# A change to a kernel

A Trainium2 kernel in raw Bass. Each change is traced through the code before it is run; then its result is given, and at the end why.

## The inputs

From the reference program:

~~~python
kernel_name = 'mk_sandwich_d2_jaxref_r8_f2eb36'
~~~

The reference program's inputs, by name, type and shape:

~~~text
L0_attn_hidden: float32 [8, 512, 128]
L0_attn_Wk: float32 [32, 128]
L0_attn_Wv: float32 [32, 128]
L0_attn_Wq: float32 [32, 128]
L0_attn_Wo: float32 [128, 32]
L0_attn_ckw: float32 [32, 4]
L0_attn_ckb: float32 [32]
L0_attn_cvw: float32 [32, 4]
L0_attn_cvb: float32 [32]
L0_attn_cqw: float32 [32, 4]
L0_attn_cqb: float32 [32]
L0_attn_mW1: float32 [32, 32]
L0_attn_mW2: float32 [32, 32]
L0_attn_aW: float32 [32, 128]
L0_attn_ab: float32 [32]
L0_attn_eW: float32 [32, 128]
L0_attn_eb: float32 [32]
L0_attn_tW: float32 [32, 128]
L0_attn_tb: float32 [32]
L0_attn_norm_g: float32 [128]
L0_attn_gW: float32 [128, 128]
L0_attn_gb: float32 [128]
L0_ffn_gate_w: float32 [8, 128]
L0_ffn_beta: float32 [8]
L0_ffn_gate_proj_w: float32 [8, 128, 256]
L0_ffn_up_proj_w: float32 [8, 128, 256]
L0_ffn_down_proj_w: float32 [8, 256, 128]
L0_ffn_shared_gate_w: float32 [1, 128, 256]
L0_ffn_shared_up_w: float32 [1, 128, 256]
L0_ffn_shared_down_w: float32 [1, 256, 128]
L1_attn_gamma: float32 [128]
L1_attn_beta: float32 [128]
L1_attn_W_in: float32 [256, 128]
L1_attn_conv_w: float32 [128, 1, 3]
L1_attn_W_x: float32 [32, 128]
L1_attn_W_dt: float32 [128, 128]
L1_attn_b_dt: float32 [128]
L1_attn_A_log: float32 [128, 16]
L1_attn_D_param: float32 [128]
L1_attn_W_out: float32 [128, 128]
L1_ffn_ln_gamma: float32 [128]
L1_ffn_ln_beta: float32 [128]
L1_ffn_router_w: float32 [8, 128]
L1_ffn_gate_up_w: float32 [8, 512, 128]
L1_ffn_down_w: float32 [8, 128, 256]
~~~

## The kernel

This version passes the check below. Parts that the changes do not touch are left out, as marked.

~~~python
from contextlib import ExitStack, contextmanager
import numpy as np
import concourse.bass as bass
from concourse import mybir
F32 = mybir.dt.float32
BF16 = mybir.dt.bfloat16
I32 = mybir.dt.int32
ALU = mybir.AluOpType
ACT = mybir.ActivationFunctionType
AX = mybir.AxisListType.X
P = 128
BATCH, SEQ, H = 8, 512, 128
# ... lines 13 to 15 left out
GROUPS, B4 = 2, 4
D = 32
CHUNK = 64
CHUNKS = SEQ // CHUNK
# ... lines 20 to 26 left out
PARTS = [
    ("proj", 6 * D), ("gate", H), ("gate_b", H), ("norm_g", H), ("wo", B4 * H),
    ("conv_w", 12), ("conv_b", 3), ("bias3", 3), ("mem", 2 * D),
# ... lines 30 to 32 left out
    ("ident", P), ("quad", P), ("neg_i", CHUNK), ("mean_bd", P), ("mean_sel", B4 * 64),
# ... lines 34 to 36 left out
AT = {}
# ... lines 38 to 42 left out
class Count:
    def __init__(self):
        self.base, self.k = 0, 0
    def one(self):
        self.k += 1
        return 1
    @property
    def now(self):
        return self.base + self.k
    @contextmanager
    def loop(self, eng, n, per):
        start = self.now
        with eng.Fori(0, n) as i:
            self.base, self.k = start + i * per, 0
# ... lines 57 to 63 stand in the diff
    with ctx:
        def sb(name, shape, dt=F32):
            return ctx.enter_context(nc.sbuf_tensor(name, shape, dt))
        def sem(name):
            return ctx.enter_context(nc.semaphore(name))
        xres = sb("xres", [P, TILES, H])
        pk = sb("pk", [P, PACKED])
        def par(name, a=0, b=None):
            at, width = AT[name]
            return pk[:, at + a:at + (width if b is None else b)]
# ... lines 74 to 78 left out
        def carve(name, shape, dt=F32):
            n = int(np.prod(shape[1:])) // (2 if dt == BF16 else 1)
            a = scratch[:, carved[0]:carved[0] + n]
            carved[0] += n
            assert carved[0] <= SCRATCH, (name, carved[0])
            if dt != F32:
                a = a.bitcast(dt)
            axes = " ".join(f"a{k}" for k in range(1, len(shape)))
            if len(shape) == 2:
                return a
            return a.rearrange(f"p ({axes}) -> p {axes}", **{f"a{k}": shape[k] for k in range(1, len(shape))})
        ident, quad = par("ident"), par("quad")
# ... lines 91 to 99 left out
        bank = ctx.enter_context(nc.psum_tensor("bank", [P, 8, 512], F32))
        S = {}
        def sg(name):
            if name not in S:
                S[name] = sem(name)
# ... lines 105 to 110 stand in the diff
            s = st[:, lo:hi, :]
            nc.vector.tensor_tensor(lnt[:, 0, 0:n], s[:, :, 1], s[:, :, 4], ALU.add).then_inc(v_step, cv.one())
            nc.vector.tensor_tensor(lnt[:, 1, 0:n], s[:, :, 1], s[:, :, 4], ALU.subtract).then_inc(v_step, cv.one())
            nc.vector.tensor_tensor(lnt[:, 2, 0:n], s[:, :, 2], s[:, :, 5], ALU.add).then_inc(v_step, cv.one())
            v.wait_ge(v_step, cv.now)
# ... lines 116 to 119 left out
            v.wait_ge(v_step, cv.now)
            if twice:
                nc.vector.tensor_tensor(var[:, lo:hi], lnt[:, 1, 0:n], lnt[:, 2, 0:n], ALU.add).then_inc(v_step, cv.one())
                v.wait_ge(v_step, cv.now)
# ... lines 124 to 163 left out
        def prep_gpsimd(pool):
            nc.gpsimd.memset(zeros[:, :], 0.0).then_inc(sg("zeros_ready"), 1)
            nc.gpsimd.memset(pow_c[:, :], -0.5).then_inc(p_step, cp.one())
            pool.wait_ge(p_step, cp.now)
            rsqrts(0, 16)
            rsqrts(16, 32)
        def prep_vector(v):
            v.sem_inc(sg("gt_free"), 1)
            v.sem_inc(sg("pre_free"), 1)
# ... lines 173 to 176 left out
            for g in range(GROUPS):
# ... lines 178 to 180 left out
                v.wait_ge(v_step, cv.now)
                moments(v, g * 16, g * 16 + 16)
            v.wait_ge(sg("rstd_ready"), 2)
            with cv.loop(v, GROUPS, 9) as g:
                def gate_add(b4):
                    v.wait_ge(sg("gt_done"), g * B4 + b4 + 1)
                    nc.vector.tensor_tensor(
                        gate_t[:, bass.ds(g * 16 + b4 * TPB, TPB), :],
                        bank[:, GB, :].rearrange("p (j c) -> p j c", j=TPB),
                        gb_n[:, None, :].broadcast_to([P, TPB, H]), ALU.add).then_inc(sg("gt_free"), 1)
                for b4 in range(B4):
                    v.wait_ge(sg("xn_free"), g * B4 + b4 + 1)
                    for j in range(TPB):
                        t = g * 16 + b4 * TPB + j
                        i = nc.vector.tensor_scalar(xn[:, b4 % 2, j, :], xres[:, t, :], mean[:, bass.ds(t, 1)],
                                                    rstd[:, bass.ds(t, 1)], ALU.subtract, ALU.mult)
                    i.then_inc(sg("xn_ready"), 1)
                    if b4 >= 1:
                        gate_add(b4 - 1)
                gate_add(B4 - 1)
                v.wait_ge(sg("pre_ready"), g + 1)
                for tap in range(4):
                    for kind in range(3):
                        src = pre[:, kind, tap:tap + SEQ]
                        dst = kvq[:, kind, g, :]
                        w = par("conv_w", kind * 4 + tap, kind * 4 + tap + 1)
                        if tap == 0:
                            i = nc.vector.tensor_scalar(dst, src, w, par("conv_b", kind, kind + 1), ALU.mult, ALU.add)
                        else:
                            i = nc.vector.scalar_tensor_tensor(dst, src, w, dst, ALU.mult, ALU.add)
                        if tap < 3:
                            i.then_inc(v_step, cv.one())
                    if tap < 3:
                        v.wait_ge(v_step, cv.now)
# ... lines 215 to 219 left out
            starts = lambda a: a.rearrange("p (c t) -> p c t", t=CHUNK)[:, :, 0:1]
# ... lines 221 to 228 left out
            v.wait_ge(v_step, cv.now)
            nc.vector.tensor_copy(starts(tmp(2)), starts(tmp(0))).then_inc(v_step, cv.one())
            nc.vector.tensor_copy(starts(tmp(3)), starts(tmp(1))).then_inc(v_step, cv.one())
            v.wait_ge(v_step, cv.now)
            nc.vector.memset(starts(tmp(0)), 0.0).then_inc(v_step, cv.one())
            nc.vector.memset(starts(tmp(1)), 0.0).then_inc(v_step, cv.one())
            v.wait_ge(v_step, cv.now)
            nc.vector.tensor_tensor_scan(flat(e_st), tmp(0), tmp(2), 0.0, ALU.mult, ALU.add).then_inc(v_step, cv.one())
            nc.vector.tensor_tensor_scan(flat(w_st), tmp(1), tmp(3), 0.0, ALU.mult, ALU.add).then_inc(v_step, cv.one())
            v.wait_ge(v_step, cv.now)
            nc.vector.tensor_tensor_scan(flat(b_st), tmp(1), flat(e_st), 0.0, ALU.mult, ALU.add).then_inc(v_step, cv.one())
            v.wait_ge(v_step, cv.now)
# ... lines 241 to 244 left out
            v.wait_ge(v_step, cv.now)
            v.sem_inc(sg("bank_free"), 1)
# ... lines 247 to 249 left out
            nc.vector.scalar_tensor_tensor(
                yco.rearrange("p (c t) -> p c t", t=CHUNK),
                bank[:, 4:8, :].rearrange("p b n -> p (b n)").rearrange("p (c t) -> p c t", t=CHUNK), 0.1,
                par("neg_i")[:, None, :].broadcast_to([P, 4 * CHUNKS, CHUNK]),
                ALU.mult, ALU.mult).then_inc(v_step, cv.one())
            v.wait_ge(v_step, cv.now)
            nc.vector.tensor_tensor_scan(xco, eta_c, yco, 0.0, ALU.mult, ALU.add).then_inc(v_step, cv.one())
            v.wait_ge(v_step, cv.now)
            nc.vector.tensor_tensor_scan(yco, keep_c, xco, 0.0, ALU.mult, ALU.add).then_inc(sg("coef_ready"), 1)
        def prep_tensor(pe):
            pe.sem_inc(sg("xn_free"), 2)
            pe.sem_inc(sg("xT_free"), 2)
            pe.wait_ge(sg("packed_in"), 16)
            pe.wait_ge(sg("gw_ready"), 1)
            with pe.Fori(0, GROUPS) as g:
                for b4 in range(B4):
                    u = g * B4 + b4
                    pe.wait_ge(sg("xn_ready"), u + 1)
                    for j in range(TPB):
                        i = nc.tensor.transpose(bank[:, TB, j * P:(j + 1) * P], xn[:, b4 % 2, j, :], ident)
# ... lines 270 to 272 left out
                    for j in range(TPB):
                        i = nc.tensor.matmul(bank[:, GB, j * H:(j + 1) * H], xT[:, b4 % 2, j * P:(j + 1) * P],
                                             gw_n[:, :], start=True, stop=True)
                    i.then_inc(sg("gt_done"), 1)
                    if b4 == 0:
                        pe.wait_ge(sg("kinds_free"), g + 1)
                    for kind in range(6):
                        i = nc.tensor.matmul(bank[D * b4:D * b4 + D, 2 + kind, :], par("proj", kind * D, kind * D + D),
                                             xT[:, b4 % 2, :], start=True, stop=True)
# ... lines 282 to 284 left out
            for k, s in enumerate((sge, sga)):
# ... lines 286 to 288 left out
            def spread(s, at):
                for b4 in range(B4):
                    for g in range(GROUPS):
                        i = nc.tensor.matmul(bank[64 * g:64 * g + 64, at + b4, :], par("mean_sel", b4 * 64, b4 * 64 + 64),
# ... lines 293 to 300 left out
        def prep_scalar(act):
            act.sem_inc(sg("kinds_free"), 1)
# ... lines 303 to 305 left out
            for n in range(2):
                for h in range(HALVES):
                    act.dma_start(rows_d[n][h].rearrange("(s p) c -> p s c", p=P),
                                  zeros[:, None, :].broadcast_to([P, HALF_SLOTS, H])).then_inc(sg("zeroed"), 16)
            act.wait_ge(sg("packed_in"), 16)
            act.wait_ge(sg("pre_zero"), 1)
            with act.Fori(0, GROUPS) as g:
                for b4 in range(B4):
                    u = g * B4 + b4
                    act.wait_ge(sg("xn_free"), u + 3)
                    act.wait_ge(sg("xT_free"), u + 1)
                    nc.scalar.activation(xT[:, b4 % 2, :], bank[:, TB, :], ACT.Identity).then_inc(sg("xT_ready"), 1)
                act.wait_ge(sg("xT_free"), g * B4 + B4 + 2)
                act.wait_ge(sg("pre_free"), g + 1)
                for kind in range(3):
                    i = nc.scalar.activation(pre[:, kind, 3:3 + SEQ], bank[:, 2 + kind, :], ACT.Identity)
                i.then_inc(sg("pre_ready"), 1)
                nc.scalar.activation(sga[:, g, :], bank[:, 5, :], ACT.Sigmoid, bias=par("bias3", 0, 1))
                nc.scalar.activation(sge[:, g, :], bank[:, 6, :], ACT.Sigmoid, bias=par("bias3", 1, 2))
                nc.scalar.activation(tabs[:, g, :], bank[:, 7, :], ACT.Abs, bias=par("bias3", 2, 3))
                nc.scalar.activation(tlin[:, g, :], bank[:, 7, :], ACT.Identity,
# ... lines 327 to 329 left out
            act.wait_ge(a_step, ca.now)
            nc.scalar.activation(tabs[:, :, :], tabs[:, :, :], ACT.Ln, bias=1.0).then_inc(sg("theta_parts"), 1)
        ks = carve("ks", [P, 2, GROUPS, CHUNK])
        vs = carve("vs", [P, 2, GROUPS, CHUNK])
        qx = carve("qx", [P, 2, GROUPS, B4, CHUNK])
        qa = carve("qa", [P, 2, GROUPS, CHUNK])
        qb = carve("qb", [P, 2, GROUPS, CHUNK])
        kh = carve("kh", [P, 2, P])
        vt = carve("vt", [P, P])
# ... lines 339 to 345 stand in the diff
        sig = carve("sig", [P, P])
        dsilu = carve("dsilu", [P, P])
        hT = carve("hT", [P, 2, GROUPS, CHUNK])
        eT = carve("eT", [P, GROUPS, CHUNK])
        p1 = carve("p1", [P, B4, CHUNK])
        p2 = carve("p2", [P, B4, CHUNK])
        sig2 = carve("sig2", [P, GROUPS, CHUNK])
        h2 = carve("h2", [P, GROUPS, CHUNK])
        h2x = carve("h2x", [P, GROUPS, B4, CHUNK])
        h2a = carve("h2a", [P, GROUPS, CHUNK])
        h2b = carve("h2b", [P, GROUPS, CHUNK])
        wc = carve("wc", [P, GROUPS, 2, D])
        sc = carve("sc", [P, GROUPS, 2, D])
        sd = carve("sd", [P, GROUPS, 2, D])
        wx = carve("wx", [P, 2, GROUPS * 2, B4, D])
# ... lines 361 to 370 stand in the diff
            return bass.ds(i * CHUNK, CHUNK)
        def expand(dst, src):
            return nc.vector.tensor_tensor(
                dst, src[:, :, :, :].rearrange("p g k d -> p (g k) d")[:, :, None, :].broadcast_to([P, 4, B4, D]),
                quad4[:, None, :, :].broadcast_to([P, 4, B4, D]), ALU.mult)
        def chunks_on(eng, step):
            step(0, 0, True, False)
            with eng.Fori(0, (CHUNKS - 2) // 2) as r:
                step(2 * r + 1, 1, True, True)
                step(2 * r + 2, 0, True, True)
            step(CHUNKS - 1, 1, True, True)
            step(CHUNKS, 0, False, True)
        def recur_gpsimd(pool):
            pool.wait_ge(sg("coef_ready"), 1)
            def stage(i, p):
                nc.gpsimd.tensor_copy(ks[:, p], kvq[:, 0, :, at(i)])
                nc.gpsimd.tensor_copy(vs[:, p], kvq[:, 1, :, at(i)])
                for g in range(GROUPS):
                    nc.gpsimd.tensor_tensor(qx[:, p, g], kvq[:, 2, g, at(i)][:, None, :].broadcast_to([P, B4, CHUNK]),
                                            quad_t.broadcast_to([P, B4, CHUNK]), ALU.mult)
                nc.gpsimd.tensor_tensor(qa[:, p], kvq[:, 2, :, at(i)], w_st[:, :, at(i)], ALU.mult)
                nc.gpsimd.tensor_tensor(qb[:, p], kvq[:, 2, :, at(i)], b_st[:, :, at(i)],
                                        ALU.mult).then_inc(sg("staged"), 1)
            def step(i, p, chain, back):
                if back:
                    pool.wait_ge(sg("h2_ready"), i)
                    nc.gpsimd.tensor_tensor(h2a[:, :, :], h2[:, :, :], w_st[:, :, at(i - 1)], ALU.mult)
                    nc.gpsimd.tensor_tensor(h2b[:, :, :], h2[:, :, :], b_st[:, :, at(i - 1)],
                                            ALU.mult).then_inc(sg("h2ab"), 1)
# ... lines 400 to 411 stand in the diff
                    if back:
                        pool.wait_ge(sg("r1_done"), i)
                    stage(i + 1, 1 - p)
                step(i, p, chain, back)
# ... lines 416 to 421 stand in the diff
                    nc.scalar.activation(sig[:, :], bank[:, A_B, 0:P], ACT.Sigmoid).then_inc(sg("sig_ready"), 1)
# ... lines 423 to 449 stand in the diff
                nc.vector.tensor_copy(wc[:, g], par("mem").rearrange("p (k d) -> p k d", k=2)).then_inc(v_step, cv.one())
            nc.vector.memset(sc[:, :, :, :], 0.0).then_inc(v_step, cv.one())
            v.wait_ge(v_step, cv.now)
# ... lines 453 to 524 stand in the diff
                expand(wx[:, 1 - p], wc).then_inc(sg("wx_ready"), 1)
                for g in range(GROUPS):
                    nc.vector.scalar_tensor_tensor(sc[:, g], sc[:, g], last(e_st, g), fresh(g, 0),
                                                   ALU.mult, ALU.add).then_inc(v_step, cv.one())
                v.wait_ge(v_step, cv.now)
# ... lines 530 to 544 stand in the diff
                step(2 * r + 2, 0, True, True)
            step(CHUNKS - 1, 1, True, True)
            step(CHUNKS, 0, False, True)
# ... lines 548 to 568 stand in the diff
            flip_w2(0)
            def step(i, p, chain, back):
                if chain:
                    pe.wait_ge(sg("staged"), i + 1)
                    pe.wait_ge(sg("wx_ready"), i + 1)
                    for g in range(GROUPS):
                        j = nc.tensor.matmul(bank[64 * g:64 * g + 64, A_B, 0:P], ks[:, p, g, :], w(p, g, 0),
                                             start=True, stop=True)
                    j.then_inc(sg("a_done"), 1)
                    for k, src in enumerate((ks, vs)):
# ... lines 579 to 593 stand in the diff
                                             start=True, stop=True)
# ... lines 595 to 607 stand in the diff
                        j = nc.tensor.matmul(bank[64 * g:64 * g + 64, PD_B, P:2 * P], eT[:, g, :], w2x[:, p, g, :],
# ... lines 609 to 626 stand in the diff
                            for b4 in range(B4):
                                j = nc.tensor.matmul(
                                    bank[D * b4:D * b4 + D, G_B + g, 64 * k:64 * k + 64],
# ... lines 630 to 638 stand in the diff
                    pe.wait_ge(sg("o_read"), n - 1)
                nc.tensor.matmul(bank[:, n % 2, :], ret[:, g, j * P:(j + 1) * P], par("wo"),
                                 start=True, stop=True).then_inc(sg("o_done"), 1)
        tiles = lambda a: a[:, :].rearrange("p (t c) -> p t c", t=TILES)
        o_all = tiles(big[2])
        carved[0] = 0
        o_sq = kvq[:, :, :, :].rearrange("p k g n -> p (k g) n")
        def post_scalar(act):
            o5 = o_all.rearrange("p (g b j) c -> p g b j c", g=GROUPS, b=B4)
            for n in range(GROUPS * TPB):
                g, j = divmod(n, TPB)
                act.wait_ge(sg("o_done"), n + 1)
                src = bank[:, n % 2, :].rearrange("p (b c) -> p b c", b=B4)
                nc.scalar.activation(o5[:, g, :, j, :], src, ACT.Identity)
# ... lines 653 to 655 left out
        def post_vector(v):
            s4 = st[:, :, 0].rearrange("p (g b j) -> p g b j", g=GROUPS, b=B4)
            for n in range(GROUPS * TPB):
                g, j = divmod(n, TPB)
                v.wait_ge(sg("o_read"), n + 1)
                nc.vector.tensor_reduce(s4[:, g, :, j], o_sq[:, n % 2, :].rearrange("p (b c) -> p b c", b=B4),
                                        AX, ALU.add).then_inc(sg("sq_read"), 1)
# ... lines 663 to 665 left out
            v.wait_ge(sg("rstd_ready"), n_asked[0])
            def gated(b):
                for t in range(b * TPB, (b + 1) * TPB):
                    i = nc.vector.scalar_tensor_tensor(o_all[:, t, :], o_all[:, t, :], rstd[:, t:t + 1],
                                                       gate_t[:, t, :], ALU.mult, ALU.mult)
# ... lines 671 to 679 stand in the diff
            vdo(v, i)
        def flow_vector(v, src, finish, twice, follow, lag):
            branch, fresh = {}, {}
            for s in range(BATCH + 2 + lag):
# ... lines 684 to 686 left out
                if 0 <= s - 1 < BATCH:
# ... lines 688 to 690 left out
                    for t in range(b * TPB, (b + 1) * TPB):
                        i = nc.vector.tensor_scalar(src[:, t, :], src[:, t, :], mean[:, t:t + 1], rstd[:, t:t + 1],
                                                    ALU.subtract, ALU.mult)
                    vdo(v, i)
                    vdo(v, nc.vector.tensor_tensor(xres[:, four, :], xres[:, four, :], src[:, four, :], ALU.add))
# ... lines 696 to 756 left out
        def route_scalar(act, n, half):
            for b in range(BATCH):
# ... lines 759 to 761 left out
                nc.scalar.activation(turned(n, b), bank[:, T0 + b % 2, :], ACT.Identity).then_inc(sg("xb_ready"), 1)
# ... lines 763 to 765 left out
        def route_tensor(pe, n):
            pe.wait_ge(sg("o_read"), GROUPS * TPB)
            def rank(h):
                pe.wait_ge(sg("hot_ready"), n * HALVES + h + 1)
                for k, w in enumerate(("before", "ones")):
# ... lines 771 to 774 left out
            for s in range(BATCH + 1):
                if s < BATCH:
# ... lines 777 to 779 left out
                    for j in range(TPB):
                        i = nc.tensor.transpose(bank[:, T0 + s % 2, j * P:(j + 1) * P], rows_of[n][:, s * TPB + j, :], ident)
# ... lines 782 to 794 left out
        def half_of(h):
            tl = slice(h * HALF, (h + 1) * HALF)
            return tl, (lambda a: a[:, tl, :]), (lambda a: a[:, tl, None].broadcast_to([P, HALF, EXPERTS]))
        def choose(v, dst, h):
            tl, of, wide = half_of(h)
            vdo(v, nc.vector.tensor_reduce(m32[:, 0, tl], of(key), AX, ALU.max))
            vdo(v, nc.vector.tensor_tensor(of(t8), of(key), wide(m32[:, 0]), ALU.is_equal))
            vdo(v, nc.vector.tensor_tensor(of(t8), of(t8), par("rank8")[:, None, :].broadcast_to([P, HALF, EXPERTS]),
                                           ALU.mult))
            vdo(v, nc.vector.tensor_reduce(m32[:, 0, tl], of(t8), AX, ALU.max))
            vdo(v, nc.vector.tensor_tensor(of(dst), of(t8), wide(m32[:, 0]), ALU.is_equal))
        def place_vector(v, n, h):
# ... lines 807 to 811 left out
            for k in range(2):
                vdo(v, nc.vector.tensor_tensor(of(t8), of(hot[k]), of(pr), ALU.mult))
                vdo(v, nc.vector.tensor_reduce(gain[:, k, tl], of(t8), AX, ALU.add))
# ... lines 815 to 823 left out
            vdo(v, nc.vector.tensor_tensor(c8, csum[:, :, HALF - 1:HALF].broadcast_to([P, EXPERTS, HALF]),
                                           par("edge", 0, HALF)[:, None, :].broadcast_to([P, EXPERTS, HALF]), ALU.is_gt))
            vdo(v, nc.vector.tensor_reduce(e8[:, 0, :], c8, AX, ALU.add))
            vdo(v, nc.vector.tensor_tensor_scan(e8[:, 1, :], par("ones", 0, EXPERTS), e8[:, 0, :], 0.0,
                                                ALU.mult, ALU.add))
            vdo(v, nc.vector.tensor_tensor(e8[:, 2, :], e8[:, 1, :], e8[:, 0, :], ALU.subtract))
            vdo(v, nc.vector.tensor_scalar(e8[:, 3, :], e8[:, 2, :], float(P), None, ALU.mult))
            vdo(v, nc.vector.tensor_tensor(of(t8b), csum[:, :, :].rearrange("p e t -> p t e"), total, ALU.subtract))
            vdo(v, nc.vector.tensor_tensor(of(t8b), of(t8b), before, ALU.add))
            vdo(v, nc.vector.tensor_tensor(of(t8b), of(t8b), e8[:, 3, :][:, None, :].broadcast_to([P, HALF, EXPERTS]),
# ... lines 834 to 844 left out
        def scatter_gpsimd(pool, n, src):
            pool.wait_ge(sg("zeroed"), 16 * 2 * HALVES)
            for h in range(HALVES):
                pool.wait_ge(sg("rows_ready"), n * HALVES + h + 1)
                for t in range(h * HALF, (h + 1) * HALF):
# ... lines 850 to 852 left out
                    for k in range(2):
                        nc.gpsimd.indirect_dma_start(
                            rows_d[n][h][:, :], bass.IndirectOffsetOnAxis(ap=row_of[:, k, t:t + 1], axis=0),
                            src[k][:, t, :], None).then_inc(sg(f"sorted{h}"), 16)
        def gather_gpsimd(pool, n, dst, flow):
            def gather(h, t):
                for k in range(2):
# ... lines 860 to 862 left out
                    ).then_inc(sg(f"back{t // TPB}"), 16)
# ... lines 864 to 896 left out
        def shared_scalar(act):
            act.sem_inc(sg("acc_ready"), 2)
# ... lines 899 to 916 left out
        def shared_vector(v):
            v.sem_inc(sg("hs_ready"), 1)
# ... lines 919 to 939 left out
        def experts_tensor(pe, n):
# ... lines 941 to 947 left out
            def slot(s, m, r):
# ... lines 949 to 952 left out
                if has(s, 0):
                    if m % 4 == 0:
                        pe.wait_ge(sg(f"rows_in{m // 4}"), dma0 + (r + 1) * 16)
                    nc.tensor.transpose(bank[:, XT + m % 2, 0:P], xr[:, m // 4, m % 4, :], ident).then_inc(sg("x_turned"), 1)
# ... lines 957 to 982 left out
        def experts_scalar(act, n):
            at0 = n * SLOTS
            dma0 = n * 16 * (SLOTS // 8)
            def slot(s, m, r):
                if has(s, 0):
                    need(act, "x_turned", s + 1, at0)
                    need(act, "gu_done", s - 1, at0)
                    nc.scalar.activation(xT2[:, m % 2, :], bank[:, XT + m % 2, 0:P], ACT.Identity).then_inc(sg("xT_in"), 1)
# ... lines 991 to 995 left out
                if has(s, 2):
# ... lines 997 to 999 left out
                    nc.scalar.activation(hTb[:, o, :], bank[:, HT + o, 0:MID], ACT.Identity).then_inc(sg("hT_in"), 1)
# ... lines 1001 to 1059 left out
        def moe0_vector(v):
# ... lines 1061 to 1063 left out
            def combine(b):
                v.wait_ge(sg(f"back{b}"), 16 * 2 * TPB)
# ... lines 1066 to 1073 left out
        def moe0_scalar(act):
            def half(h):
                tl, of, _ = half_of(h)
                act.wait_ge(sg("lg_out"), (h + 1) * BATCH // HALVES)
                nc.scalar.activation(of(pr), of(lg), ACT.Sigmoid).then_inc(sg("pr_ready"), 1)
# ... lines 1079 to 1123 left out
        def ssm_start(v):
# ... lines 1125 to 1127 left out
            v.sem_inc(sg("cv_free"), 2)
        def ssm_slot_vector(v, s, asked):
# ... lines 1130 to 1139 left out
            if in_batch(s, 2):
                b, p = s - 2, s % 2
                v.wait_ge(sg("bc_first"), b + 1)
                nc.vector.tensor_tensor(bcr[0:ROWS, p], bank[0:ROWS, 7, :], bch[0:ROWS, p], ALU.subtract).then_inc(sg("bc_rest"), 1)
# ... lines 1144 to 1152 left out
            if in_batch(s, 2):
                b, p = s - 2, s % 2
                v.wait_ge(sg("bc_second"), b + 1)
                nc.vector.tensor_tensor(at_b(bc3, b)[64:ROWS], bcr[64:ROWS, p], bcm[64:ROWS, p], ALU.subtract).then_inc(sg("bc_third"), 1)
# ... lines 1157 to 1160 left out
        def ssm_prep_tensor(pe):
            pe.sem_inc(sg("f_turned"), 2)
# ... lines 1163 to 1184 left out
        def ssm_prep_scalar(act):
            act.sem_inc(sg("z_ready"), 2)
            act.sem_inc(sg("xz_free"), 2)
            act.sem_inc(sg("xc_ready"), 2)
            act.sem_inc(sg("bc_read"), 1)
            act.wait_ge(sg("xxp_zero"), 1)
            def slot(s, p):
                if in_batch(s, 2):
                    b = s - 2
                    act.wait_ge(sg("dtbc_done"), b + 1)
                    act.sem_inc(sg("act_go"), 1)
                    nc.scalar.activation(at_b(bc3, b)[0:32], bank[0:32, 7, :], ACT.Identity)
                    nc.scalar.activation(bch[0:ROWS, p], bank[0:ROWS, 7, :], ACT.Identity).then_inc(sg("bc_first"), 1)
# ... lines 1198 to 1202 left out
                if in_batch(s, 2):
# ... lines 1204 to 1207 left out
                    act.sem_inc(sg("bc_read"), 1)
                    nc.scalar.activation(at_b(bc3, b)[32:64], bcr[32:64, p], ACT.Identity)
                    nc.scalar.activation(bcm[64:ROWS, p], bcr[64:ROWS, p], ACT.Identity).then_inc(sg("bc_second"), 1)
                if in_batch(s, 1):
                    b = s - 1
                    act.wait_ge(sg("cv_done"), b + 1)
                    act.sem_inc(sg("cv_free"), 1)
                    nc.scalar.activation(at_b(xc, b), cvd[:, 1 - p], ACT.Silu).then_inc(sg("xc_ready"), 1)
                if in_batch(s, 0):
                    act.wait_ge(sg("xz_done"), s + 1)
                    act.sem_inc(sg("xz_free"), 1)
                    act.wait_ge(sg("cv_free"), s + 1)
                    nc.scalar.activation(xxp[:, p, 1:SEQ + 1], bank[:, 2 + p, :], ACT.Identity).then_inc(sg("xx_ready"), 1)
# ... lines 1221 to 1225 left out
            act.wait_ge(a_step, ca.now)
# ... lines 1227 to 1280 left out
        def scan_scalar(act):
            act.wait_ge(sg("dt_ready"), 2)
            def batch(b, back):
                for s in range(STATE):
                    u = b * STATE + s
                    need(act, "state_ready", u - 1)
                    act.sem_inc(sg("act_go"), 1)
# ... lines 1288 to 1290 left out
                    nc.scalar.activation(cs[:, s % 2], bank[:, CB + s % 2, :], ACT.Identity).then_inc(sg("cs_ready"), 1)
# ... lines 1292 to 1353 left out
        def place1(v, h):
# ... lines 1355 to 1358 left out
            nc.vector.tensor_tensor(of(key), of(lg), wide(m32[:, 0]), ALU.subtract).then_inc(sg("key_ready"), 1)
# ... lines 1360 to 1373 left out
        def moe1_vector(v):
# ... lines 1375 to 1382 left out
            for s in range(BATCH + 1):
                if s < BATCH:
                    four = slice(s * TPB, (s + 1) * TPB)
                    v.wait_ge(sg(f"back{s}"), 2 * 16 * 2 * TPB)
# ... lines 1387 to 1517 left out
    for name, (at, width) in AT.items():
# ... lines 1519 to 1542 left out
~~~

## The check

Each version is built for the chip and then run in the instruction-level simulator with its race detector on. The run must end, and the outputs must be finite and agree with the reference within bounds. A version can fail by a data race, a semaphore race, a deadlock, NaN or inf, wrong values, a read of memory that it has not written, or a refusal by the build. The simulator fills memory that was never written with NaN and refuses most reads of bytes that still belong to an earlier tile.

## Change 1, to the kernel above

~~~diff
--- before.py
+++ after.py
@@ -57,7 +57,7 @@
             yield i
             assert self.k == per, f"{self.k} increments in a round, {per} said"
         self.base, self.k = start + n * per, 0
-STEPS_V = 15
+STEPS_V = 19
 SCRATCH = 20500
 def build(nc, x_d, packed_d, up0_d, down0_d, up1_d, down1_d, out_d):
     ctx = ExitStack()
@@ -105,6 +105,9 @@
             return S[name]
         v_step, p_step, a_step = sg("v_step"), sg("p_step"), sg("a_step")
         cv, cp, ca = Count(), Count(), Count()
+        def vdo(v, i):
+            i.then_inc(v_step, cv.one())
+            v.wait_ge(v_step, cv.now)
         def moments(v, lo, hi, twice=False):
             n = hi - lo
             lnt = lnts[:, n_asked[0] % 2]
@@ -339,7 +342,9 @@
         de = carve("de", [P, 2, P])
         dec = carve("dec", [P, 2, 2, P])
         dexy = carve("dexy", [P, 2, 2, P])
+        cxy = carve("cxy", [P, 2, B4])
         sq = carve("sq", [P, 2, P])
+        sqe = carve("sqe", [P, P])
         skh = carve("skh", [P, 2, B4])
         sde = carve("sde", [P, 2, B4])
         cl = carve("cl", [P, 3, B4])
@@ -361,10 +366,12 @@
         sx = carve("sx", [P, 2, GROUPS * 2, B4, D])
         w2x = carve("w2x", [P, 2, GROUPS, P])
         ret = carve("ret", [P, GROUPS, SEQ])
-        A_B, KV_B, SC_B, TR_B, PD_B, G_B, W2_B = 0, 1, 2, 3, 4, 5, 7
+        A_B, KV_B, SC_B, TR_B, PD_B, G_B, R_B = 0, 1, 2, 3, 4, 5, 7
         y5 = yco.rearrange("p (b c t) -> p b c t", b=B4, c=CHUNKS)
         x5 = xco.rearrange("p (b c t) -> p b c t", b=B4, c=CHUNKS)
         quad_t = quad4[:, :, 0:1]
+        w2_bank = bank[:, KV_B, 256:512]
+        r_bank = bank[:, R_B, :].rearrange("p (g k t) -> p g k t", g=GROUPS, k=4)
         def grp(a, g):
             return a[64 * g:64 * g + 64]
         def at(i):
@@ -400,12 +407,6 @@
                 if chain:
                     pool.wait_ge(sg("norm_ready"), i + 1)
                     nc.gpsimd.tensor_tensor(cl[:, 2, :], cl[:, 1, :], pow_c[:, 0:B4], ALU.pow).then_inc(sg("clip_ready"), 1)
-                    pool.wait_ge(sg("dec_ready"), i + 1)
-                    nc.gpsimd.tensor_tensor(
-                        dexy[:, :, 0, :].rearrange("p k (b d) -> p k b d", b=B4),
-                        dec[:, p].rearrange("p k (b d) -> p k b d", b=B4),
-                        x5[:, :, i, CHUNK - 1:CHUNK][:, None, :, :].broadcast_to([P, 2, B4, D]),
-                        ALU.mult).then_inc(sg("dx_ready"), 1)
             stage(0, 0)
             def both(i, p, chain, back):
                 if chain and not (isinstance(i, int) and i == CHUNKS - 1):
@@ -416,6 +417,10 @@
             chunks_on(pool, both)
         def recur_scalar(act):
             act.wait_ge(sg("coef_ready"), 1)
+            act.sem_inc(sg("ret_ready"), 1)
+            def turned_w2(p):
+                nc.scalar.activation(w2x[:, p], w2_bank.rearrange("p (g n) -> p g n", g=2),
+                                     ACT.Identity).then_inc(sg("w2_ready"), 1)
             def step(i, p, chain, back):
                 if chain:
                     act.wait_ge(sg("a_done"), i + 1)
@@ -423,27 +428,25 @@
                     act.wait_ge(sg("kv_done"), i + 1)
                     nc.scalar.activation(kh[:, 0, :], bank[:, KV_B, 0:P], ACT.Identity)
                     nc.scalar.activation(vt[:, :], bank[:, KV_B, P:2 * P], ACT.Identity).then_inc(sg("kv_ready"), 1)
+                if back:
+                    act.wait_ge(sg("r1_done"), i)
+                    nc.scalar.activation(sig2[:, :, :], r_bank[:, :, 0, :], ACT.Sigmoid).then_inc(sg("sig2_ready"), 1)
+                if chain:
                     act.wait_ge(sg("hT_done"), i + 1)
                     nc.scalar.activation(hT[:, p], bank[:, TR_B, 0:P].rearrange("p (g t) -> p g t", g=2),
                                          ACT.Identity).then_inc(sg("hT_ready"), 1)
                 if chain and back:
                     act.wait_ge(sg("w2_done"), i + 1)
-                    nc.scalar.activation(w2x[:, p], bank[:, W2_B, 0:2 * P].rearrange("p (g n) -> p g n", g=2),
-                                         ACT.Identity).then_inc(sg("w2_ready"), 1)
-                if back:
-                    act.wait_ge(sg("r1_done"), i)
-                    nc.scalar.activation(sig2[:, :, :], bank[:, G_B:G_B + 2, 0:CHUNK], ACT.Sigmoid).then_inc(sg("sig2_ready"), 1)
+                    turned_w2(p)
                 if chain:
                     act.wait_ge(sg("eT_done"), i + 1)
                     nc.scalar.activation(eT[:, :, :], bank[:, TR_B, P:2 * P].rearrange("p (g t) -> p g t", g=2),
                                          ACT.Identity).then_inc(sg("eT_ready"), 1)
                 if back:
                     act.wait_ge(sg("r3_done"), i)
-                    nc.scalar.activation(ret[:, :, at(i - 1)], bank[:, G_B:G_B + 2, CHUNK:2 * CHUNK],
-                                         ACT.Identity).then_inc(sg("ret_ready"), 1)
+                    nc.scalar.activation(ret[:, :, at(i - 1)], r_bank[:, :, 1, :], ACT.Identity).then_inc(sg("ret_ready"), 1)
             act.wait_ge(sg("w2_done"), 1)
-            nc.scalar.activation(w2x[:, 0], bank[:, W2_B, 0:2 * P].rearrange("p (g n) -> p g n", g=2),
-                                 ACT.Identity).then_inc(sg("w2_ready"), 1)
+            turned_w2(0)
             chunks_on(act, step)
         def recur_vector(v):
             for g in range(GROUPS):
@@ -453,72 +456,70 @@
             v.wait_ge(sg("coef_ready"), 1)
             expand(sx[:, 0], sc)
             expand(wx[:, 0], wc).then_inc(sg("wx_ready"), 1)
-            def chain_a(i, p):
+            heads = lambda a: a.rearrange("p k (b d) -> p k b d", b=B4)
+            def hidden(i, p, first):
                 v.wait_ge(sg("sig_ready"), i + 1)
                 a = bank[:, A_B, 0:P]
-                v.wait_ge(sg("hT_done"), i) if not (isinstance(i, int) and i == 0) else None
+                if not first:
+                    v.wait_ge(sg("hT_done"), i)
                 nc.vector.tensor_tensor(kh[:, 1, :], a, sig[:, :], ALU.mult).then_inc(sg("h_ready"), 1)
                 v.wait_ge(sg("h_ready"), i + 1)
-                nc.vector.scalar_tensor_tensor(dsilu[:, :], a, 1.0, kh[:, 1, :], ALU.add, ALU.subtract).then_inc(v_step, cv.one())
-                v.wait_ge(v_step, cv.now)
+                vdo(v, nc.vector.scalar_tensor_tensor(dsilu[:, :], a, 1.0, kh[:, 1, :], ALU.add, ALU.subtract))
                 nc.vector.tensor_tensor(dsilu[:, :], dsilu[:, :], sig[:, :], ALU.mult).then_inc(v_step, cv.one())
                 v.wait_ge(sg("kv_ready"), i + 1)
-                nc.vector.tensor_tensor(sq[:, :, :], kh[:, :, :], kh[:, :, :], ALU.mult).then_inc(v_step, cv.one())
-                v.wait_ge(v_step, cv.now)
-                nc.vector.tensor_reduce(skh[:, :, :], sq[:, :, :].rearrange("p k (b d) -> p k b d", b=B4), AX,
-                                        ALU.add).then_inc(v_step, cv.one())
+                vdo(v, nc.vector.tensor_tensor(sq[:, :, :], kh[:, :, :], kh[:, :, :], ALU.mult))
+                nc.vector.tensor_reduce(skh[:, :, :], heads(sq[:, :, :]), AX, ALU.add).then_inc(v_step, cv.one())
                 v.wait_ge(sg("pred_done"), i + 1)
                 nc.vector.tensor_tensor(de[:, 1, :], bank[:, PD_B, 0:P], vt[:, :], ALU.subtract).then_inc(sg("e_ready"), 1)
-            def back_a(i):
+            def read_hidden(i):
                 v.wait_ge(sg("sig2_ready"), i)
-                nc.vector.tensor_tensor(h2[:, :, :], bank[:, G_B:G_B + 2, 0:CHUNK], sig2[:, :, :],
-                                        ALU.mult).then_inc(sg("h2_ready"), 1)
+                nc.vector.tensor_tensor(h2[:, :, :], r_bank[:, :, 0, :], sig2[:, :, :], ALU.mult).then_inc(sg("h2_ready"), 1)
                 v.wait_ge(sg("h2_ready"), i)
                 nc.vector.tensor_tensor(h2x[:, :, :, :], h2[:, :, None, :].broadcast_to([P, GROUPS, B4, CHUNK]),
                                         quad_t[:, None, :, :].broadcast_to([P, GROUPS, B4, CHUNK]),
                                         ALU.mult).then_inc(sg("h2x_ready"), 1)
-            def chain_b(i, p):
+            def e_norm(i):
+                v.wait_ge(sg("e_ready"), i + 1)
+                vdo(v, nc.vector.tensor_tensor(sqe[:, :], de[:, 1, :], de[:, 1, :], ALU.mult))
+                vdo(v, nc.vector.tensor_reduce(sde[:, 1, :], sqe[:, :].rearrange("p (b d) -> p b d", b=B4), AX, ALU.add))
+                vdo(v, nc.vector.tensor_tensor(sde[:, 1, :], sde[:, 1, :], skh[:, 1, :], ALU.mult))
+            def norms(i, p):
                 v.wait_ge(sg("dh_done"), i + 1)
-                nc.vector.tensor_tensor(de[:, 0, :], bank[:, PD_B, P:2 * P], dsilu[:, :], ALU.mult).then_inc(v_step, cv.one())
-                v.wait_ge(v_step, cv.now)
-                v.wait_ge(sg("e_ready"), i + 1)
-                nc.vector.tensor_tensor(sq[:, :, :], de[:, :, :], de[:, :, :], ALU.mult).then_inc(v_step, cv.one())
-                v.wait_ge(v_step, cv.now)
-                nc.vector.tensor_reduce(sde[:, :, :], sq[:, :, :].rearrange("p k (b d) -> p k b d", b=B4), AX,
-                                        ALU.add).then_inc(v_step, cv.one())
-                v.wait_ge(v_step, cv.now)
-                nc.vector.tensor_tensor(sde[:, :, :], sde[:, :, :], skh[:, :, :], ALU.mult).then_inc(v_step, cv.one())
-                v.wait_ge(v_step, cv.now)
-                nc.vector.tensor_tensor(cl[:, 0, :], sde[:, 0, :], sde[:, 1, :], ALU.add).then_inc(v_step, cv.one())
-                v.wait_ge(v_step, cv.now)
+                vdo(v, nc.vector.tensor_tensor(de[:, 0, :], bank[:, PD_B, P:2 * P], dsilu[:, :], ALU.mult))
+                vdo(v, nc.vector.tensor_tensor(sqe[:, :], de[:, 0, :], de[:, 0, :], ALU.mult))
+                vdo(v, nc.vector.tensor_reduce(sde[:, 0, :], sqe[:, :].rearrange("p (b d) -> p b d", b=B4), AX, ALU.add))
+                vdo(v, nc.vector.tensor_tensor(sde[:, 0, :], sde[:, 0, :], skh[:, 0, :], ALU.mult))
+                vdo(v, nc.vector.tensor_tensor(cl[:, 0, :], sde[:, 0, :], sde[:, 1, :], ALU.add))
                 nc.vector.tensor_scalar(cl[:, 1, :], cl[:, 0, :], 25.0, None, ALU.max).then_inc(sg("norm_ready"), 1)
-            def back_b(i):
+            def read_weights(i):
                 v.wait_ge(sg("s2_done"), i)
-                nc.vector.tensor_tensor(p2[:, :, :], bank[:, SC_B, 0:256].rearrange("p (b t) -> p b t", b=B4),
+                nc.vector.tensor_tensor(p2[:, :, :], bank[:, SC_B, 256:512].rearrange("p (b t) -> p b t", b=B4),
                                         y5[:, :, i - 1, :], ALU.mult).then_inc(sg("p2_ready"), 1)
-            def chain_c(i, p):
+            def update(i, p):
                 v.wait_ge(sg("s1_done"), i + 1)
                 nc.vector.tensor_tensor(p1[:, :, :], bank[:, SC_B, 0:256].rearrange("p (b t) -> p b t", b=B4),
                                         y5[:, :, i, :], ALU.mult).then_inc(sg("p1_ready"), 1)
                 v.wait_ge(sg("clip_ready"), i + 1)
-                nc.vector.tensor_tensor(
-                    dec[:, p].rearrange("p k (b d) -> p k b d", b=B4),
-                    de[:, :, :].rearrange("p k (b d) -> p k b d", b=B4),
-                    cl[:, 2, :][:, None, :, None].broadcast_to([P, 2, B4, D]), ALU.mult).then_inc(sg("dec_ready"), 1)
-                v.wait_ge(sg("dec_ready"), i + 1)
-                nc.vector.tensor_tensor(
-                    dexy[:, :, 1, :].rearrange("p k (b d) -> p k b d", b=B4),
-                    dec[:, p].rearrange("p k (b d) -> p k b d", b=B4),
-                    y5[:, :, i, CHUNK - 1:CHUNK][:, None, :, :].broadcast_to([P, 2, B4, D]),
-                    ALU.mult).then_inc(sg("dy_ready"), 1)
+                for w, coef in enumerate((x5, y5)):
+                    j = nc.vector.tensor_tensor(cxy[:, w, :, None], coef[:, :, i, CHUNK - 1:CHUNK], cl[:, 2, :, None],
+                                                ALU.mult)
+                vdo(v, j)
+                for k in range(2):
+                    j = nc.vector.tensor_tensor(
+                        heads(dexy[:, k]), de[:, k, :].rearrange("p (b d) -> p b d", b=B4)[:, None, :, :].broadcast_to([P, 2, B4, D]),
+                        cxy[:, :, :, None].broadcast_to([P, 2, B4, D]), ALU.mult)
+                j.then_inc(sg("dxy_ready"), 1)
+                nc.vector.tensor_tensor(heads(dec[:, p]), heads(de[:, :, :]),
+                                        cl[:, 2, :][:, None, :, None].broadcast_to([P, 2, B4, D]),
+                                        ALU.mult).then_inc(sg("dec_ready"), 1)
                 v.wait_ge(sg("g_done"), i + 1)
                 last = lambda a, g: a[:, g, bass.ds(i * CHUNK + CHUNK - 1, 1)]
                 fresh = lambda g, w: bank[:, G_B + g, 0:128].rearrange("p (k w d) -> p k w d", k=2, w=2)[:, :, w, :]
                 for g in range(GROUPS):
                     nc.vector.scalar_tensor_tensor(sd[:, g], sc[:, g], last(b_st, g), fresh(g, 1),
                                                    ALU.mult, ALU.add).then_inc(v_step, cv.one())
-                v.wait_ge(v_step, cv.now)
                 for g in range(GROUPS):
+                    v.wait_ge(v_step, cv.now - 1)
                     nc.vector.scalar_tensor_tensor(wc[:, g], wc[:, g], last(w_st, g), sd[:, g],
                                                    ALU.mult, ALU.add).then_inc(v_step, cv.one())
                 v.wait_ge(v_step, cv.now)
@@ -530,15 +531,16 @@
                 expand(sx[:, 1 - p], sc).then_inc(sg("sx_ready"), 1)
             def step(i, p, chain, back):
                 if chain:
-                    chain_a(i, p)
+                    hidden(i, p, not back)
                 if back:
-                    back_a(i)
+                    read_hidden(i)
                 if chain:
-                    chain_b(i, p)
+                    e_norm(i)
+                    norms(i, p)
                 if back:
-                    back_b(i)
+                    read_weights(i)
                 if chain:
-                    chain_c(i, p)
+                    update(i, p)
             step(0, 0, True, False)
             with cv.loop(v, (CHUNKS - 2) // 2, 2 * STEPS_V) as r:
                 step(2 * r + 1, 1, True, True)
@@ -548,21 +550,21 @@
         def recur_tensor(pe):
             def flip_w2(p):
                 for g in range(GROUPS):
-                    i = nc.tensor.transpose(bank[:, W2_B, g * P:(g + 1) * P],
+                    i = nc.tensor.transpose(w2_bank[:, g * P:(g + 1) * P],
                                             wx[:, p, 2 * g + 1].rearrange("p b d -> p (b d)"), ident)
                 i.then_inc(sg("w2_done"), 1)
             def w(p, g, k):
                 return wx[:, p, 2 * g + k].rearrange("p b d -> p (b d)")
             def s(p, g, k):
                 return sx[:, p, 2 * g + k].rearrange("p b d -> p (b d)")
-            def back_sum(p, k, src, pair, a, b, col):
+            def read_out(p, k, src, a, b):
                 for g in range(GROUPS):
-                    o = bank[:, G_B + g, col:col + CHUNK]
+                    o = r_bank[:, g, k, :]
                     nc.tensor.matmul(o, w(p, g, k), a[:, g, :], start=True, stop=False)
                     nc.tensor.matmul(o, s(p, g, k), b[:, g, :], start=False, stop=True)
                     for b4 in range(B4):
-                        i = nc.tensor.matmul(bank[D * b4:D * b4 + D, G_B + g, col:col + CHUNK],
-                                             grp(dec[:, p, pair, D * b4:D * b4 + D], g), grp(src[:, b4, :], g),
+                        i = nc.tensor.matmul(r_bank[D * b4:D * b4 + D, g, k, :],
+                                             grp(dec[:, p, k, D * b4:D * b4 + D], g), grp(src[:, b4, :], g),
                                              start=False, stop=True, skip_group_check=True)
                 return i
             pe.wait_ge(sg("wx_ready"), 1)
@@ -579,15 +581,10 @@
                         j = nc.tensor.transpose(bank[:, KV_B, k * P:(k + 1) * P],
                                                 src[:, p].rearrange("p g t -> p (g t)"), ident)
                     j.then_inc(sg("kv_done"), 1)
+                    pe.wait_ge(sg("h_ready"), i + 1)
+                    nc.tensor.transpose(bank[:, TR_B, 0:P], kh[:, 1, :], ident).then_inc(sg("hT_done"), 1)
                     if back:
                         flip_w2(p)
-                if back:
-                    pe.wait_ge(sg("p1_ready"), i)
-                    pe.wait_ge(sg("sx_ready"), i)
-                    back_sum(1 - p, 0, p1, 0, qa[:, 1 - p], qb[:, 1 - p], 0).then_inc(sg("r1_done"), 1)
-                if chain:
-                    pe.wait_ge(sg("h_ready"), i + 1)
-                    nc.tensor.transpose(bank[:, TR_B, 0:P], kh[:, 1, :], ident).then_inc(sg("hT_done"), 1)
                     pe.wait_ge(sg("hT_ready"), i + 1)
                     for g in range(GROUPS):
                         j = nc.tensor.matmul(bank[64 * g:64 * g + 64, PD_B, 0:P], hT[:, p, g, :], w(p, g, 1),
@@ -595,13 +592,6 @@
                     j.then_inc(sg("pred_done"), 1)
                     pe.wait_ge(sg("e_ready"), i + 1)
                     nc.tensor.transpose(bank[:, TR_B, P:2 * P], de[:, 1, :], ident).then_inc(sg("eT_done"), 1)
-                if back:
-                    pe.wait_ge(sg("h2x_ready"), i)
-                    for g in range(GROUPS):
-                        j = nc.tensor.matmul(bank[64 * g:64 * g + 64, SC_B, 0:256], hT[:, 1 - p, g, :],
-                                             h2x[:, g].rearrange("p b t -> p (b t)"), start=True, stop=True)
-                    j.then_inc(sg("s2_done"), 1)
-                if chain:
                     pe.wait_ge(sg("eT_ready"), i + 1)
                     pe.wait_ge(sg("w2_ready"), i + 1)
                     for g in range(GROUPS):
@@ -609,18 +599,23 @@
                                              start=True, stop=True)
                     j.then_inc(sg("dh_done"), 1)
                 if back:
-                    pe.wait_ge(sg("p2_ready"), i)
-                    pe.wait_ge(sg("h2ab"), i)
-                    back_sum(1 - p, 1, p2, 1, h2a, h2b, CHUNK).then_inc(sg("r3_done"), 1)
+                    pe.wait_ge(sg("h2x_ready"), i)
+                    for g in range(GROUPS):
+                        j = nc.tensor.matmul(bank[64 * g:64 * g + 64, SC_B, 256:512], hT[:, 1 - p, g, :],
+                                             h2x[:, g].rearrange("p b t -> p (b t)"), start=True, stop=True)
+                    j.then_inc(sg("s2_done"), 1)
                 if chain:
                     for g in range(GROUPS):
                         j = nc.tensor.matmul(bank[64 * g:64 * g + 64, SC_B, 0:256], ks[:, p, g, :],
                                              qx[:, p, g].rearrange("p b t -> p (b t)"), start=True, stop=True)
                     j.then_inc(sg("s1_done"), 1)
-                    pe.wait_ge(sg("dx_ready"), i + 1)
-                    pe.wait_ge(sg("dy_ready"), i + 1)
-                    if back:
-                        pe.wait_ge(sg("ret_ready"), i)
+                if back:
+                    pe.wait_ge(sg("p2_ready"), i)
+                    pe.wait_ge(sg("h2ab"), i)
+                    pe.wait_ge(sg("ret_ready"), i)
+                    read_out(1 - p, 1, p2, h2a, h2b).then_inc(sg("r3_done"), 1)
+                if chain:
+                    pe.wait_ge(sg("dxy_ready"), i + 1)
                     pe.sem_inc(sg("g_started"), 1)
                     for g in range(GROUPS):
                         for k in range(2):
@@ -630,9 +625,14 @@
                                     grp(kh[:, k, D * b4:D * b4 + D], g), grp(dexy[:, k, :, D * b4:D * b4 + D], g),
                                     start=True, stop=True)
                     j.then_inc(sg("g_done"), 1)
+                    pe.wait_ge(sg("p1_ready"), i + 1)
+                    pe.wait_ge(sg("dec_ready"), i + 1)
+                    if back:
+                        pe.wait_ge(sg("sx_ready"), i)
+                    read_out(p, 0, p1, qa[:, p], qb[:, p]).then_inc(sg("r1_done"), 1)
             chunks_on(pe, step)
         def post_tensor(pe):
-            pe.wait_ge(sg("ret_ready"), CHUNKS)
+            pe.wait_ge(sg("ret_ready"), CHUNKS + 1)
             for n in range(GROUPS * TPB):
                 g, j = divmod(n, TPB)
                 if n >= 2:
@@ -671,9 +671,6 @@
                 vdo(v, i)
                 stats(v, o_all, b)
             flow_vector(v, o_all, gated, False, lambda s, asked: route_slot_vector(v, 0, lead0, place0, s, asked), ROUTE_LAG)
-        def vdo(v, i):
-            i.then_inc(v_step, cv.one())
-            v.wait_ge(v_step, cv.now)
         def stats(v, src, b):
             for t in range(b * TPB, (b + 1) * TPB):
                 i = nc.vector.bn_stats(st[:, t, :], src[:, t, :])
~~~

### Trace

1. Hunks in order.
- `STEPS_V` 15 to 19; `vdo` moves up.
- New carves `cxy` (8 words) and `sqe` (128 words).
- Bank 7 becomes `R_B`, with `r_bank` as [g, k, t], region (g, k) at columns 256g + 64k. `w2_bank` is bank 1, columns 256:512.
- GpSimd loses the `dexy` write, the `dec_ready` wait and `dx_ready`.
- ScalarE: one extra `ret_ready` at the start, `sig2` read earlier, `w2x`, `sig2`, `ret` read from the new places.
- VectorE: steps renamed, `e_norm` split off, `cxy` and both halves of `dexy` written here, `dxy_ready` new, `p2` read from bank 2 columns 256:512, the wait before `wc` moves into the loop.
- TensorE: reordered; `read_out(p, 0, ...)` moves to the end of the chain part, waiting on `p1_ready`, `dec_ready` at i + 1 and `sx_ready` at i.
- `post_tensor` waits for `CHUNKS + 1`; old `vdo` removed.

2. Does 19 match? `v_step` increments in a full step: `hidden` 4 (dsilu twice, sq, skh), `e_norm` 3, `norms` 5, `update` 1 (cxy) + 2 (sd) + 2 (wc) + 2 (sc) = 7. Total 19; a round of two steps gives 38 = `2 * STEPS_V`. The assert holds.

3. The `wc` wait. Base n; the two `sd` writes bring the count to n + 2. For g = 0 the wait is n + 1, which covers `sd[:, 0]`. `wc[:, 0]` makes `cv.now` n + 3, so g = 1 waits for n + 2, which covers `sd[:, 1]`, VectorE's queue being strict FIFO per the Trainium skill, "PSUM — Partial Sum Buffer". Both reads are covered.

4. New names. `sqe` is written by the square in `e_norm` and read by the reduce after a `vdo`. `skh[:, 1]` is read after two `vdo` waits whose counts include the `skh` increment. `cxy` is written after `clip_ready >= i + 1` and read after `vdo(v, j)`. `heads(dexy[:, k])` is [P, w, b, d], and TensorE reads `dexy[:, k, :, ...]` as w, matching `fresh(g, w)`. Operands are SBUF, except single PSUM inputs on VectorE.

5. `sx_ready` counts. The first `expand(sx[:, 0], sc)` carries no increment. Each `update(i)` ends with `expand(sx[:, 1 - p], sc).then_inc(sg("sx_ready"), 1)`, so after step i the count is i + 1 and `sx[:, p]` for chunk i comes from `update(i - 1)`, count i. `read_out(p, 0, ...)` in step i reads `s(p, g, 0)` after `sx_ready >= i`: correct for i = 1 to 7. For i = 0, `wx_ready >= 1` comes from the instruction issued after the `sx` expand. `read_out(1 - p, 1, ...)` in step i reads `sx[:, 1 - p]` of chunk i - 1, already waited for in step i - 1. Its overwrite by `update(i)` follows `g_done >= i + 1`, issued after those matmuls; matmuls complete in program order.

6. `ret_ready`. It starts at 1 and reaches i + 1 after the `ret` copy of step i. TensorE's wait `ret_ready >= i` in step i: i = 1 is met by the start value, i = 4 needs the copy of step 3, i = 8 needs step 7. The final value 9 equals `CHUNKS + 1`. With the engine-attached increments following `r3_done`, which follows the earlier wait, each value has one source.

7. Bank 7 across engines. TensorE's `read_out(1 - p, 1)` in step i must follow the readers of region k = 0: `sig2` on ScalarE, then `h2` on VectorE. It waits for `h2ab >= i`, which GpSimd raises after `h2_ready >= i`, after `sig2_ready >= i`. That chain closes it.

8. The other bank 7 pair. ScalarE in step i runs `activation(ret[:, :, at(i - 1)], r_bank[:, :, 1, :], ...)` after `r3_done >= i`. TensorE in the same step then writes bank 7 again with `read_out(p, 0, p1, ...)`. Is that write ordered after the `ret` read? Its waits are `dxy_ready >= i + 1`, `p1_ready >= i + 1`, `dec_ready >= i + 1`, `sx_ready >= i`. All are VectorE increments. VectorE's waits on other engines in step i are `sig_ready`, `hT_done`, `kv_ready`, `pred_done`, `sig2_ready`, `dh_done`, `s2_done`, `s1_done`, `clip_ready` and `g_done`; none derives from the `ret` copy, the last ScalarE instruction of step i. The earlier wait `ret_ready >= i` covers only step i - 1's copy, because of the start value. For i = 1: ScalarE reads columns 64:128 and 320:384 of bank 7 on all 128 partitions, while TensorE writes columns 0:64 and 256:320 with only `ret_ready >= 1` behind it. The Trainium skill, "PSUM — Partial Sum Buffer", states that two engines on one bank and quadrant collide even at disjoint columns. The removed block `if back: pe.wait_ge(sg("ret_ready"), i)`, with the old count, ordered the copy of the same step before later writes to its bank. Now nothing does: an unordered bank conflict in steps 1 to 7.

9. Bank 1. TensorE's `flip_w2(p)` writes columns 256:512 after `h_ready >= i + 1`. ScalarE reads `kh[:, 0]` and `vt` from columns 0:256 after `kv_done`. `h_ready` is raised in `hidden` after `sig_ready` but before `v.wait_ge(sg("kv_ready"), i + 1)`. So in step 1, `flip_w2(1)` is unordered against the `kh` and `vt` reads of bank 1: a second conflict, earlier in the step than step 8's. Before that, the start-up `turned_w2(0)` reads bank 1 after `w2_done >= 1`, while step 0's k and v transposes wait only for `staged` and `wx_ready`: unordered as well, and the earliest.

10. Bank 2. VectorE reads columns 256:512 in `read_weights` after `s2_done >= i`. TensorE issues the s1 matmuls into columns 0:256 directly after s2, with no wait. Before the change `p2_ready >= i` stood in front of s1; now it comes after. Read and write overlap on the same bank: another conflict from step 1 on.

11. Values in `read_out`. g = 0 and g = 1 now share bank 7, but each group's accumulation ends before the next `start=True`, so cleared bits cost nothing. With `stop=True` and `skip_group_check=True` the slice matmuls add onto bits set by their own group. Row tiles 0 and 64 (g = 0, 1) now write one bank, separated by full-row matmuls; a further possible collision.

12. Deadlock. GpSimd's `stage(i + 1)` waits for `r1_done >= i`, raised at the end of TensorE step i - 1; ScalarE's `sig2` needs the same. TensorE's `hT_ready` wait follows with no cycle.

13. Weighing. The build count agrees and no wait cycle appears. Four PSUM bank pairs lack an order: bank 1 at start-up (`turned_w2(0)` against the k, v transposes), bank 1 in `flip_w2`, bank 2 for s1 against `p2`, bank 7 for `ret`. All are structural, with no happens-before on any schedule. The forecast is a data race, met first in bank 1 or bank 2.

Verdict before the run: it fails with a data race (chance of passing: 30 in 100).

### Result

The version failed with a data race.

~~~text
PsumBankConflict: PSUM bank conflict (core 0): PE WRITE(bank) and the earlier Activation READ(bank) both use PSUM bank 1, partitions 0-31, and nothing orders them: the earlier instruction is Activation instruction #31 and engine PE is only synchronized with Activation instructions through #30.
Prior Instruction I-7631 : ACT Activation wait:S[w2_done]>=1 out=[dt.float32@scratch_set+18736:[[20500, 128], [1, 256]]] in=[dt.float32@bank_set+768:[[4096, 128], [1, 256]], 0, 1, 0] func=ActivationFunctionType.Identity  update:S[w2_ready]++1
Current Instruction I-5168 :  PE Matmult out=[dt.float32@bank_set+512:[[4096, 128], [1, 128]]] in=[dt.float32@pk_set+2081:[[3153, 128], [1, 128]], dt.float32@scratch_set+9996:[[20500, 128], [1, 128]]] start_tensor_calc=True stop_tensor_calc=True is_transpose=True tile_size=(128, 128) tile_position=(0, 0) 
~~~

## Trying a fix

Step 9 found it: I-7631 is the start-up turned_w2(0) reading bank 1; I-5168 is step 0's k transpose. A w2_ready wait must stand between them. Step 9's kv_ready, step 10's p2_ready and step 8's ret_ready gaps are closed too.

~~~diff
--- before.py
+++ after.py
@@ -570,4 +570,5 @@
             pe.wait_ge(sg("wx_ready"), 1)
             flip_w2(0)
+            pe.wait_ge(sg("w2_ready"), 1)
             def step(i, p, chain, back):
                 if chain:
@@ -585,4 +586,5 @@
                     nc.tensor.transpose(bank[:, TR_B, 0:P], kh[:, 1, :], ident).then_inc(sg("hT_done"), 1)
                     if back:
+                        pe.wait_ge(sg("kv_ready"), i + 1)
                         flip_w2(p)
                     pe.wait_ge(sg("hT_ready"), i + 1)
@@ -605,4 +607,5 @@
                                              h2x[:, g].rearrange("p b t -> p (b t)"), start=True, stop=True)
                     j.then_inc(sg("s2_done"), 1)
+                    pe.wait_ge(sg("p2_ready"), i)
                 if chain:
                     for g in range(GROUPS):
@@ -611,5 +614,4 @@
                     j.then_inc(sg("s1_done"), 1)
                 if back:
-                    pe.wait_ge(sg("p2_ready"), i)
                     pe.wait_ge(sg("h2ab"), i)
                     pe.wait_ge(sg("ret_ready"), i)
@@ -630,4 +632,5 @@
                     if back:
                         pe.wait_ge(sg("sx_ready"), i)
+                        pe.wait_ge(sg("ret_ready"), i + 1)
                     read_out(p, 0, p1, qa[:, p], qb[:, p]).then_inc(sg("r1_done"), 1)
             chunks_on(pe, step)
~~~

Each bank shared by a TensorE write and an earlier read now has a completion wait between them. ret_ready reaches i + 1 after step i's copy because it starts at 1. The four waits need only ScalarE and VectorE work whose own inputs TensorE has already issued, so no cycle arises. No space or v_step count changes. What remains is a conflict resting on left-out lines or on the shared row tiles of bank 7. Chance of passing: 85 in 100.

The patched version failed with a data race.

~~~text
PsumBankConflict: PSUM bank conflict (core 0): PE WRITE(bank) and the earlier PE WRITE(bank) both use PSUM bank 7, partitions 0-31, and nothing orders them: the earlier instruction is PE instruction #173 and engine PE is only synchronized with PE instructions through #154. PSUM collision: two Tensor Engine matmuls from different row tiles (stationary operands at SBUF partitions 0 and 64, tiling mode 64x32) write the same PSUM bank quadrant (partitions 0-31 and 0-31) without ordering. The PE array runs different row tiles of one tiling mode concurrently; on trn2 this is NRT error 1004 (PSUM_COLLISION) at 4 or more fp32 columns per matmul and silently wrong sums at 1-2 columns. Order the two with a semaphore wait, or put them on different banks. (neuron-cc's scheduler fences such pairs, in a pass concourse does not run; Tile serializes the accesses to each PSUM bank.)
[cut]
~~~

### A second try, on top of the first

The bank 1 conflict is gone, and a second fault that it hid now shows. The message names two PE writes, #173 and a current one that the cut leaves out, from stationary operands at partitions 0 and 64 into bank 7, partitions 0-31. They come from the slice matmuls of read_out: grp(dec[...], g) starts at partition 0 for g = 0 and 64 for g = 1. The change put both groups into r_bank, where G_B + g gave each its own bank. Step 11 named this as possible. Between the groups of one call only queue order stands, so g = 1 needs a wait on g = 0's last slice. Consecutive calls are already ordered: h2ab follows r1_done, and ret_ready at i + 1 follows r3_done. A private semaphore keeps the bank layout; step i's calls count 2i and 2i + 1.

~~~diff
--- before.py
+++ after.py
@@ -558,5 +558,5 @@
             def s(p, g, k):
                 return sx[:, p, 2 * g + k].rearrange("p b d -> p (b d)")
-            def read_out(p, k, src, a, b):
+            def read_out(p, k, src, a, b, n):
                 for g in range(GROUPS):
                     o = r_bank[:, g, k, :]
@@ -567,4 +567,7 @@
                                              grp(dec[:, p, k, D * b4:D * b4 + D], g), grp(src[:, b4, :], g),
                                              start=False, stop=True, skip_group_check=True)
+                    if g == 0:
+                        i.then_inc(sg("r_rows"), 1)
+                        pe.wait_ge(sg("r_rows"), n)
                 return i
             pe.wait_ge(sg("wx_ready"), 1)
@@ -616,5 +619,5 @@
                     pe.wait_ge(sg("h2ab"), i)
                     pe.wait_ge(sg("ret_ready"), i)
-                    read_out(1 - p, 1, p2, h2a, h2b).then_inc(sg("r3_done"), 1)
+                    read_out(1 - p, 1, p2, h2a, h2b, i * 2).then_inc(sg("r3_done"), 1)
                 if chain:
                     pe.wait_ge(sg("dxy_ready"), i + 1)
@@ -633,5 +636,5 @@
                         pe.wait_ge(sg("sx_ready"), i)
                         pe.wait_ge(sg("ret_ready"), i + 1)
-                    read_out(p, 0, p1, qa[:, p], qb[:, p]).then_inc(sg("r1_done"), 1)
+                    read_out(p, 0, p1, qa[:, p], qb[:, p], i * 2 + 1).then_inc(sg("r1_done"), 1)
             chunks_on(pe, step)
         def post_tensor(pe):
~~~

The wait stands after g = 0's slices, so every g = 1 write into bank 7 follows their completion. Step 0 counts 1, step i counts 2i and 2i + 1, and step 8 ends at 16, so each wait meets the increment just issued and cannot deadlock. One more semaphore is used, and the limit on names rests on left-out lines. Another hidden conflict is possible, though the printed banks now appear ordered. Chance of passing: 84 in 100.

The patched version passed the check.

The last run confirms the two patches together; no hunk was tested alone, and the patched version was not run on a chip. Both order real accesses, so they cure the faults. Given up are the overlaps of step 0's first matmuls and transposes with `turned_w2(0)`, of the s1 matmuls with the `p2` read, of `flip_w2(p)` with the `kh` and `vt` copies, of `read_out(p, 0, ...)` with the `ret` copy, and of g = 0's slices with g = 1's matmuls. The older `ret_ready >= i` wait is now redundant.

## Why change 1 failed

The rule comes from the Trainium skill, "PSUM — Partial Sum Buffer": two engines on one bank and quadrant collide even at disjoint columns. Before the change `W2_B` was 7, a bank that the k and v transposes did not touch, so start-up needed no wait.

The second fault has its own rule, from the same page: two TensorE writes from different row tiles of one tiling mode into one bank and quadrant collide too. Queue order is not enough between them; a completion wait, an explicit drain or separate banks would do. Before the change `G_B + g` gave each group its own bank.

A chip would be harmed if the two overlap in time: the same page reports `PSUM_COLLISION`, status 1004, and wrong data for colliding reads.

The trace in hindsight. Step 9 decided the first fault: its closing sentence names `turned_w2(0)` against step 0's k and v transposes as the earliest conflict. Step 13 hedged with "bank 1 or bank 2"; the first message settles bank 1.

Step 11 named the second fault as "a further possible collision", and the second run reported it; the full-row matmuls between the slices did not order them. Step 13's four pairs leave it out.

The other pairs, in `flip_w2` (step 9), in bank 2 (step 10) and at the `ret` copy (step 8), were never run to a report. The patched version has a wait for each.

To carry over. When a change packs a PSUM region into free columns of a bank that is already in use, list every access to that bank by another engine, the start-up code before the loop included, and by TensorE from another row tile, and find the wait that orders each pair that shares a quadrant; disjoint columns in one bank and quadrant do not separate them.
